# A change to a kernel

A Trainium2 kernel in raw Bass. Each change is traced through the code before it is run; then its result is given, and at the end why.

## The inputs

From the reference program:

~~~python
kernel_name = 'mk_flamingo_gated_d1_seqx_r2_7133c5'
~~~

The reference program's inputs, by name, type and shape:

~~~text
x: float32 [16, 256, 512]
ctx_1024: float32 [16, 256, 512]
g_xattn: float32 [1]
g_ffn: float32 [1]
L0_xattn_igate_kernel: float32 [1536, 8]
L0_xattn_igate_bias: float32 [8]
L0_xattn_fgate_kernel: float32 [1536, 8]
L0_xattn_fgate_bias: float32 [8]
L0_ffn_w_gate: float32 [2048, 512]
L0_ffn_w_up: float32 [2048, 512]
L0_ffn_w_down: float32 [512, 2048]
~~~

## The kernel

This version passes the check below. Parts that the changes do not touch are left out, as marked.

~~~python
from contextlib import ExitStack
import concourse.bass as bass
from concourse import mybir
F32 = mybir.dt.float32
F16 = mybir.dt.float16
BF16 = mybir.dt.bfloat16
ALU = mybir.AluOpType
ACT = mybir.ActivationFunctionType
AX_X = mybir.AxisListType.X
P = 128
MAGIC32 = 12582912.0
MAGIC16 = 1536.0
# ... lines 13 to 18 left out
GATE_K, POST_K, LN2_K = 3, 11, 13
QUANT_K = 6
GATES, CUMSUM, A_ROWS, MAX_COLS = 0, 1, 2, 3
FULL = 4
HEAD_TILES = 2
GATE_TILES = 4
def gated_block(nc, x, ctx_t, ctx_v, small_in, w_gate, w_up, w_down, max_rows, out):
    B, S, D = x.shape
    NH = 8
# ... lines 28 to 30 left out
    KD = D // P
    KF = FF // P
    CH = 512
    NC = FF // CH
    NP = NH // 2
    VW = HD + 1
    LAST = B - 1
    assert T == 2 and KD == 4 and NC == 4 and NH == 8 and KF == 16 and B % 2 == 0
    with ExitStack() as stack:
# ... lines 40 to 43 left out
        def sem(name):
            return stack.enter_context(nc.semaphore(name))
# ... lines 46 to 57 left out
        warm = sb("warm", [P, CH], BF16)
# ... lines 59 to 64 left out
        winv = sb("winv", [P, 3], F32)
        wprod = sb("wprod", [P, 3], F32)
        xs = [sb(f"xs{i}", [P, T, D], F32) for i in range(2)]
# ... lines 68 to 82 left out
        mrow = sb("mrow", [NH, S], F32)
        negm = sb("negm", [P, T, NH], F32)
        enm = [sb(f"enm{i}", [P, T, NH], F32) for i in range(2)]
        dmat = sb("dmat", [P, NH, 3, P], F32)
# ... lines 87 to 96 left out
        yo = ysq
        x2 = [sb(f"x2_{i}", [P, T, D], F32) for i in range(2)]
# ... lines 99 to 117 left out
        hqT = stage[1][:, FF * 3:FF * 3 + FF // 2].bitcast(BF16).rearrange("p (k s) -> p k s", s=P)
        hmax = sb("hmax", [P, T], F32)
        hm1 = sb("hm1", [P, T], F32)
        rhm = sb("rhm", [P, T], F32)
# ... lines 122 to 133 stand in the diff
        asum_done = [sem(f"asum_done{i}") for i in range(2)]
        total_done = sem("total_done")
        winv_step = sem("winv_step")
        w_scaled = [sem(f"w_scaled{m}") for m in range(3)]
        w_low = sem("w_low")
        w_ready = [sem(f"w_ready{m}") for m in range(3)]
        tanh_done = sem("tanh_done")
        x_in = [sem(f"x_in{i}") for i in range(2)]
        ct_in = [sem(f"ct_in{i}") for i in range(2)]
        v_in = [sem(f"v_in{i}") for i in range(2)]
        gp_passed, dve_passed, pe_passed = sem("gp_passed"), sem("dve_passed"), sem("pe_passed")
        stat_step = sem("stat_step")
        rstd_step = sem("rstd_step")
        q_ready = sem("q_ready")
        tp_full = sem("tp_full")
        tp_free = sem("tp_free")
        a_full = [sem(f"a_full{i}") for i in range(2)]
# ... lines 151 to 156 stand in the diff
        enm_ready = sem("enm_ready")
        e_low = sem("e_low")
        e_done = sem("e_done")
        d_ready = sem("d_ready")
        sq_ready = sem("sq_ready")
        post_step = sem("post_step")
        rms_step = sem("rms_step")
        x2_ready = [sem(f"x2_ready{t}") for t in range(T)]
# ... lines 165 to 180 left out
        def at(n, *batches):
            return isinstance(n, int) and n in batches
        ITER = 8
        STEPS = [(b, b + 1 if b < LAST else None, b + 2 if b + 1 < LAST else None) for b in range(B)]
        def bank_order():
            uses = [("column", 0, 0), ("column", 1, 0)] + [("score", 0, kd) for kd in range(KD)] + [("token", 0, 0)]
            for b, n, m in STEPS:
                if n is not None:
                    uses += [("score", n, kd) for kd in range(KD)]
                if b > 0:
                    uses.append(("hidden", b - 1, 1))
                if m is not None:
                    uses.append(("column", m, 0))
                uses.append(("hidden", b, 0))
                if n is not None:
                    uses.append(("token", n, 0))
# ... lines 197 to 203 stand in the diff
                if m is not None:
                    uses += [("gate", m, i) for i in range(4)]
            return {use: k for k, use in enumerate(uses)}
        BANK, ROWS = bank_order(), row_order()
# ... lines 208 to 220 left out
        def row_use(kind, n, i):
            if isinstance(n, int):
                return ROWS[kind, n, i]
            return 2 * NP * n + (ROWS[kind, MID, i] - 2 * NP * MID)
        def gate_use(n, i):
            return row_use("gate", n, i)
        def head_use(n, p):
            return row_use("head", n, p)
        def loads_of(n, par):
            return 8 * (n - par) + 16
        def alone(eng, passed):
            eng.sem_inc(passed, 1)
        PW = FF * D // P // 4
        WINV, WSUM = (3, 6, 11), (1, 4, 9)
# ... lines 235 to 252 left out
        def _(sp):
            sp.dma_start(small[:, :], small_in).then_inc(small_ready, 16)
            def keys(n, par):
                sp.dma_start(xs[par][:, :, :], x[bass.ds(n, 1), :, :].rearrange("o (t p) d -> p (o t) d", p=P)).then_inc(x_in[par], 16)
                sp.dma_start(cT[par][:, :, :], ctx_t[bass.ds(n, 1), :, :].rearrange("o (k p) s -> p (o k) s", p=P)).then_inc(ct_in[par], 16)
            def padded_values(n, par):
                sp.dma_start(values[par][:, :, :, :],
                             ctx_v[bass.ds(n, 1), :, :, :].rearrange("o (t p) h v -> p (o t) h v", p=P)).then_inc(v_in[par], 16)
            def weights(m, w, first, last):
                wv = w.rearrange("(k p) f -> p k f", p=P)
                for i in range(first, last):
                    if m == 2:
                        sp.wait_ge(w_ready[0], i + 1)
                        src = wv[:, KD * i:KD * (i + 1), :]
                    else:
                        src = wv[:, :, CH * i:CH * (i + 1)]
                    sp.dma_start(by_rows(weight_piece(m, i)), src).then_inc(w_in[m][i], 16)
            def load(n, par):
                for t in range(T):
                    sp.wait_ge(x2_ready[t], n - 1)
                keys(n, par)
                padded_values(n, par)
            def spread_max(m, par):
# ... lines 276 to 301 stand in the diff
                if m is not None:
                    spread_max(m, par)
                if m is not None and not at(m, LAST):
                    load(m + 1, 1 - par)
                store(b, 0)
            schedule(sp, step)
            store(LAST, 1)
            for t in range(T):
                sp.wait_ge(out_done[t], 16 * B)
        @block.gpsimd
        def _(gp):
            nc.gpsimd.memset(warm[:, :], 1.0).then_inc(consts, 1)
            nc.gpsimd.memset(ident[:, :], 0.0).then_inc(consts, 1)
            gp.wait_ge(consts, 2)
            nc.gpsimd.affine_select(out=ident[:, :], in_=ident[:, :], compare_op=ALU.not_equal, fill=1.0,
                                    base=0, pattern=[[-1, P]], channel_multiplier=1).then_inc(consts, 1)
            nc.gpsimd.memset(eps_ln[:, :], LN_EPS).then_inc(consts, 1)
            nc.gpsimd.memset(upper[:, :], 1.0).then_inc(consts, 1)
            nc.gpsimd.memset(ones[:, :], 1.0).then_inc(consts, 1)
# ... lines 321 to 330 stand in the diff
                gp.wait_ge(winv_step, WINV[m])
                w = weight_piece(m, i)
                nc.gpsimd.tensor_scalar(w, w, winv[:, m:m + 1], MAGIC32, ALU.mult, ALU.add).then_inc(w_scaled[m], 1)
            def masks(n, p):
                gp.wait_ge(e_done, NP * n + p + 1)
                alone(gp, gp_passed)
                for e in range(2):
                    dv = dmat[:, 2 * p + e, 0:3:2, :]
                    nc.gpsimd.affine_select(out=dv, in_=dv, compare_op=ALU.is_ge, fill=0.0, base=0,
                                            pattern=[[0, 2], [1, P]], channel_multiplier=-1).then_inc(d_ready, 1)
            def residual(n, npar):
                gp.wait_ge(post_step, POST_K * n + 11)
                if not at(n, 0, 1):
                    gp.wait_ge(o_ready, 2 * n - 2)
                nc.gpsimd.tensor_tensor(x2[npar][:, 1, :], yo[:, 1, :], xs[npar][:, 1, :], ALU.add).then_inc(x2_ready[1], 1)
            def token_factor(n, npar):
                gp.wait_ge(ln2_step, LN2_K * n + 10)
                alone(gp, gp_passed)
                nc.gpsimd.tensor_scalar(dd[:, :], am2[:, :], 1.0 / 127.0, 0.0, ALU.mult, ALU.add).then_inc(token_scale, 1)
                gp.wait_ge(token_scale, 3 * n + 1)
                nc.gpsimd.tensor_tensor(dd2[:, :], dd[:, :], dd[:, :], ALU.mult).then_inc(token_scale, 1)
                gp.wait_ge(token_scale, 3 * n + 2)
                if at(n, 0):
                    gp.wait_ge(winv_step, WINV[1] + 2)
                alone(gp, gp_passed)
                nc.gpsimd.tensor_scalar(dd2[:, :], dd2[:, :], wprod[:, 1:2], 0.0, ALU.mult, ALU.add).then_inc(token_scale, 1)
                gp.wait_ge(token_scale, 3 * n + 3)
                nc.gpsimd.tensor_tensor(c3[npar][:, :], dd2[:, :], dd[:, :], ALU.mult).then_inc(c3_ready, 1)
            def hidden_factor(b, t):
                gp.wait_ge(quant_step, QUANT_K * (2 * b + t) + 3)
                if at(b, 0) and t == 0:
# ... lines 362 to 380 stand in the diff
                    masks(n, 1)
                    masks(n, 2)
                    masks(n, 3)
# ... lines 384 to 389 stand in the diff
                    token_factor(n, 1 - par)
                hidden_factor(b, 1)
                if m is not None:
                    masks(m, 0)
            schedule(gp, step)
        @block.scalar
        def _(act):
            act.wait_ge(small_ready, 16)
            nc.scalar.activation(tanhs[:, :], tanhs[:, :], ACT.Tanh).then_inc(tanh_done, 1)
            nc.scalar.preload_act_table_set("natural_log_exp_and_others")
            def magnitudes(m, i, before):
                act.wait_ge(w_in[m][i], 16)
                if before:
                    act.wait_ge(asum_done[1], before)
                nc.scalar.activation(wdT[:, 0:KD, :], by_rows(weight_piece(m, i)), ACT.Abs, accum_out=asum[:, m, i:i + 1]).then_inc(asum_done[1], 1)
            def scale_weight(m, i):
                act.wait_ge(winv_step, WINV[m])
                w = weight_piece(m, i)
                nc.scalar.activation(w, w, ACT.Copy, scale=winv[:, m:m + 1], bias=MAGIC32).then_inc(w_scaled[m], 1)
            def sign_weight(m, i, scaled):
                act.wait_ge(w_scaled[m], scaled)
                nc.scalar.activation(ternary_piece(m, i), by_rows(weight_piece(m, i)), ACT.Sign,
                                     bias=minus_magic[:, :]).then_inc(w_ready[m], 1)
            def relu_square(b, t, c):
                k = 8 * b + 4 * t + c
                act.wait_ge(g_full, k + 1)
                if not (isinstance(k, int) and k < 2):
                    act.wait_ge(h_done, k - 1)
                nc.scalar.activation(relu[:, c % 2, :], gb[c % 2][:, :], ACT.Relu).then_inc(g_free, 1)
                act.wait_ge(g_free, k + 1)
                nc.scalar.activation(relu[:, c % 2, :], relu[:, c % 2, :], ACT.Square).then_inc(r2_ready, 1)
            def columns(m, dst, t):
                act.wait_ge(a_full[t], column_use(m) + 1)
                nc.scalar.activation(dst[:, :, t * P:(t + 1) * P],
                                     ab[t][:, :].rearrange("p (k s) -> p k s", s=P), ACT.Copy).then_inc(a_free[t], 1)
            def hidden_cols(b, t):
                if not (at(b, 0) and t == 0):
                    act.wait_ge(y_full, 2 * b + t)
                act.wait_ge(a_full[0], hidden_use(b, t) + 1)
                nc.scalar.activation(hqT[:, 0:KF // 2, :], abh[0].rearrange("p (k s) -> p k s", s=P), ACT.Copy,
                                     bias=-MAGIC16).then_inc(a_free[0], 1)
            def quantise_high(b, t):
                act.wait_ge(quant_step, QUANT_K * (2 * b + t) + 5)
                nc.scalar.activation(hq[t][:, FF // 2:], h[t][:, FF // 2:FF], ACT.Copy, scale=hqs[:, t:t + 1],
                                     bias=MAGIC16).then_inc(hq_high, 1)
            def tokens(n, npar):
                for t in range(T):
                    act.wait_ge(a_full[t], token_use(n) + 1)
                    nc.scalar.activation(xqT[npar][:, t, :, :], abh[t][:, 0:D].rearrange("p (k s) -> p k s", s=P), ACT.Copy,
                                         bias=-MAGIC16).then_inc(a_free[t], 1)
# ... lines 440 to 447 stand in the diff
                                         bias=a[npar][:, 1, hd:hd + 1], scale=-1.0).then_inc(e_low, 1)
                for e in range(2):
                    hd = 2 * p + e
                    act.wait_ge(e_low, NH * n + hd + 1)
                    dh = dmat[:, hd, 0:2, :].rearrange("p c s -> p (c s)")
                    last = nc.scalar.activation(dh, dh, ACT.Exp, bias=a[npar][:, 0, hd:hd + 1], scale=-1.0)
                last.then_inc(e_done, 1)
            def heads(n, p):
                if p == 0 and not at(n, 0):
                    act.wait_ge(ln2_step, LN2_K * n)
                act.wait_ge(tp_full, FULL * (head_use(n, p) + 1))
                nc.scalar.activation(ysb[:, :, 2 * p:2 * p + 2, :],
                                     tp[:, 0:T * 2 * VW].rearrange("p (t e v) -> p t e v", t=T, e=2),
                                     ACT.Copy).then_inc(tp_free, 1)
            def rstd_of(variances, logs, out_tile, step_sem, base):
                nc.scalar.activation(logs, variances, ACT.Ln, bias=eps_ln[:, :]).then_inc(step_sem, 1)
                act.wait_ge(step_sem, base + 1)
                nc.scalar.activation(out_tile, logs, ACT.Exp, scale=-0.5).then_inc(step_sem, 1)
            def squares(n):
                act.wait_ge(tp_free, head_use(n, NP - 1) + 1)
# ... lines 468 to 470 left out
            def head_rms(n):
                act.wait_ge(post_step, POST_K * n + 8)
                nc.scalar.activation(lz[:, :, :], zz2[:, :, :], ACT.Ln, bias=eps_rms[:, :]).then_inc(rms_step, 1)
                act.wait_ge(rms_step, 2 * n + 1)
                nc.scalar.activation(rz[:, :, :], lz[:, :, :], ACT.Exp, scale=-0.5).then_inc(rms_step, 1)
# ... lines 476 to 478 left out
            def tokens_rstd(n):
                act.wait_ge(ln2_step, LN2_K * n + 4)
                rstd_of(mv2[:, :, 1], lnv2[:, :], rstd2[:, :], ln2_act, 2 * n)
            def quantise_second(n):
                act.wait_ge(ln2_step, LN2_K * n + 12)
                nc.scalar.activation(xq[:, 1, :], xm[:, 1, :], ACT.Copy, scale=qs[:, 1:2], bias=MAGIC16).then_inc(xq_ready, 1)
            def forget_gate(m):
                act.wait_ge(gate_step, GATE_K * m + 1)
                nc.scalar.activation(eabs[:, :, :], nabs[:, :, :], ACT.Exp).then_inc(gate_act, 1)
                act.wait_ge(gate_act, 2 * m + 1)
                nc.scalar.activation(lpe[:, :, :], eabs[:, :, :], ACT.Ln, bias=1.0).then_inc(gate_act, 1)
            act.wait_ge(consts, 4)
# ... lines 491 to 519 stand in the diff
            def step(b, n, m, par):
                npar = 1 - par
                prev = not at(b, 0)
                third = at(b, 0)
                if n is not None:
# ... lines 525 to 536 stand in the diff
                if m is not None:
                    attention_rstd(m)
# ... lines 539 to 551 stand in the diff
                if prev:
                    hidden_cols(b - 1, 1)
                if n is not None:
                    heads(n, 3)
# ... lines 556 to 559 left out
                quantise_high(b, 0)
                if m is not None:
                    forget_gate(m)
# ... lines 563 to 574 stand in the diff
                hidden_cols(b, 0)
                if third:
                    sign_weight(2, 2, 4)
                    sign_weight(2, 3, 4)
                relu_square(b, 1, 2)
                if n is not None:
                    quantise_second(n)
                relu_square(b, 1, 3)
                if n is not None:
                    tokens(n, npar)
                if m is not None:
                    exponentials(m, 0, par)
# ... lines 587 to 590 left out
        def _(dve):
            def weight_scale(m):
                base = WINV[m] - 3
                dve.wait_ge(total_done, m + 1)
                nc.vector.tensor_reduce(wmean[:, m:m + 1], yb[:, 0:4], axis=AX_X, op=ALU.add).then_inc(winv_step, 1)
                dve.wait_ge(winv_step, base + 1)
                nc.vector.tensor_scalar(wmean[:, m:m + 1], wmean[:, m:m + 1], 1.0 / (FF * D), QUANT_EPS,
                                        ALU.mult, ALU.max).then_inc(winv_step, 1)
                dve.wait_ge(winv_step, base + 2)
                nc.vector.reciprocal(winv[:, m:m + 1], wmean[:, m:m + 1]).then_inc(winv_step, 1)
            def magnitudes(m, i):
                dve.wait_ge(w_in[m][i], 16)
                nc.vector.tensor_reduce(asum[:, m, i:i + 1], weight_piece(m, i), axis=AX_X, op=ALU.add,
                                        apply_absolute_value=True).then_inc(asum_done[0], 1)
            def round_weight(i):
                dve.wait_ge(w_scaled[1], i + 1)
                nc.vector.tensor_scalar(ternary_piece(1, i), by_rows(weight_piece(1, i)), MAGIC32, -1.0,
                                        ALU.subtract, ALU.max).then_inc(w_low, 1)
                dve.wait_ge(w_low, i + 1)
                nc.vector.tensor_scalar(ternary_piece(1, i), ternary_piece(1, i), 1.0, None, ALU.min).then_inc(w_ready[1], 1)
            def hidden(b, t, c):
# ... lines 612 to 614 left out
                nc.vector.tensor_tensor(h[t][:, c * CH:(c + 1) * CH], relu[:, c % 2, :], ub[c % 2][:, :],
# ... lines 616 to 683 left out
            def cumulative(m, par):
                dve.wait_ge(tp_full, FULL * (gate_use(m, CUMSUM) + 1))
                cs = tp[:, 0:T * NH].rearrange("p (t g) -> p t g", t=T)
                nc.vector.tensor_copy(csum[:, :, :], cs).then_inc(gate_step, 1)
                nc.vector.tensor_tensor(a[par][:, :, :], gates[:, :, 0:NH], cs, ALU.subtract).then_inc(tp_free, 1)
            def running_max(m, par):
                dve.wait_ge(tp_full, FULL * (gate_use(m, A_ROWS) + 1))
                nc.vector.tensor_tensor_scan(mrow[:, :], tp[0:NH, 0:S], zeros8[:, :], LOWEST,
                                             ALU.max, ALU.add).then_inc(tp_free, 1)
            def negated_max(m):
                dve.wait_ge(tp_full, FULL * (gate_use(m, MAX_COLS) + 1))
                dve.wait_ge(gate_step, GATE_K * (m + 1))
                nc.vector.scalar_tensor_tensor(negm[:, :, :], tp[:, 0:T * NH].rearrange("p (t g) -> p t g", t=T),
                                               -1.0, csum[:, :, :], ALU.mult, ALU.subtract).then_inc(tp_free, 1)
            def weigh(n, hd):
                dve.wait_ge(a_full[hd % 2], score_use(n, hd // 2) + 1)
                dve.wait_ge(d_ready, NH * n + hd + 1)
                dh = dmat[:, hd, :, :].rearrange("p c s -> p (c s)")
                nc.vector.scalar_tensor_tensor(dh, ab[hd % 2][:, 0:3 * P], HD ** -0.5, dh,
                                               ALU.mult, ALU.mult).then_inc(a_free[hd % 2], 1)
# ... lines 704 to 728 left out
            def scale_heads(n):
                dve.wait_ge(rms_step, 2 * n + 2)
                nc.vector.scalar_tensor_tensor(scl[:, :, :], rz[:, :, :], tanhs[:, 0:1], rn[:, :, :],
                                               ALU.mult, ALU.mult).then_inc(post_step, 1)
                dve.wait_ge(post_step, POST_K * n + 9)
                for t in range(T):
                    nc.vector.tensor_tensor(yo[:, t, :].rearrange("p (h d) -> p h d", d=HD), ysb[:, t, :, 0:HD],
                                            scl[:, t, :, None].to_broadcast([P, NH, HD]), ALU.mult).then_inc(post_step, 1)
            def residual(n, npar):
                dve.wait_ge(post_step, POST_K * n + 10)
                if not at(n, 0, 1):
                    dve.wait_ge(o_ready, 2 * n - 3)
                nc.vector.tensor_tensor(x2[npar][:, 0, :], yo[:, 0, :], xs[npar][:, 0, :], ALU.add).then_inc(x2_ready[0], 1)
            def token_stats(n, npar):
                k = LN2_K * n
                for t in range(T):
                    dve.wait_ge(x2_ready[t], n + 1)
                    nc.vector.bn_stats(st2[:, t, :], x2[npar][:, t, :]).then_inc(ln2_step, 1)
                for t in range(T):
                    dve.wait_ge(ln2_step, k + 1 + t)
                    alone(dve, dve_passed)
                    nc.vector.bn_aggr(mv2[:, t, :], st2[:, t, :]).then_inc(ln2_step, 1)
            def token_centres(n, npar):
                k = LN2_K * n
                for t in range(T):
                    dve.wait_ge(ln2_step, k + 3 + t)
                    nc.vector.tensor_scalar(xm[:, t, :], x2[npar][:, t, :], mv2[:, t, 0:1], None, ALU.subtract).then_inc(ln2_step, 1)
                for t in range(T):
                    dve.wait_ge(ln2_step, k + 5 + t)
                    nc.vector.tensor_reduce(amax[:, t:t + 1], xm[:, t, :], axis=AX_X, op=ALU.max,
                                            apply_absolute_value=True).then_inc(ln2_step, 1)
            def quantise_tokens(n):
# ... lines 761 to 765 left out
                if not at(n, 0):
# ... lines 767 to 773 left out
                nc.vector.tensor_scalar(xq[:, 0, :], xm[:, 0, :], qs[:, 0:1], MAGIC16, ALU.mult, ALU.add).then_inc(ln2_step, 1)
            attention_stats(0, 0)
            attention_norm(0, 0)
            dve.wait_ge(q_ready, Q_K)
# ... lines 778 to 836 stand in the diff
                    weigh(n, 7)
                if m is not None:
                    attention_norm(m, par)
                hidden_max(b, 0, 0)
                hidden(b, 0, 3)
                if prev:
# ... lines 843 to 846 left out
                if not prev:
# ... lines 848 to 861 left out
                if n is not None:
                    scale_heads(n)
                if prev:
                    output(b - 1, 1, npar)
                if m is not None:
                    cumulative(m, par)
                if n is not None:
                    residual(n, npar)
                if m is not None:
                    running_max(m, par)
                if n is not None:
                    token_stats(n, npar)
                hidden(b, 1, 0)
                if n is not None:
                    token_centres(n, npar)
# ... lines 877 to 881 left out
                if m is not None:
                    negated_max(m)
# ... lines 884 to 889 left out
            schedule(dve, step)
            hidden_cols(LAST, 1)
            output(LAST, 1, LAST % 2)
# ... lines 893 to 900 stand in the diff
            def chunk(b, t, c, par, first=0, last=2):
                k = 8 * b + 4 * t + c
                if c == 0:
                    pe.wait_ge(a_free[t], token_use(b) + 1)
                for bank, w, full, free, ready in ((gb, wgT, g_full, g_free, w_ready[0]), (ub, wuT, u_full, h_done, w_ready[1]))[first:last]:
                    if at(b, 0) and t == 0:
# ... lines 907 to 909 left out
                    for d in range(KD):
                        last = nc.tensor.matmul(bank[c % 2][:, :], xqT[par][:, t, d, :], w[:, d, c * CH:(c + 1) * CH],
                                                start=(d == 0), stop=(d == KD - 1))
                    last.then_inc(full, 1)
            def hidden_transposes(b, t):
                use = hidden_use(b, t)
                for e in range(2):
# ... lines 917 to 921 left out
                    for s in range(KF // 2):
                        piece = e * KF // 2 + s
                        last = nc.tensor.transpose(abh[e][:, s * P:(s + 1) * P], hq[t][:, piece * P:(piece + 1) * P], identh[:, :])
                    last.then_inc(a_full[e], 1)
            def down(b, t, first, last):
                for c in range(first, last):
                    if c == 0 and not (at(b, 0) and t == 0):
# ... lines 929 to 931 left out
                    if at(b, 0) and t == 0 and c % KD == 0:
                        pe.wait_ge(w_ready[2], c // KD + 1)
                    done = nc.tensor.matmul(yb[:, :], hqT[:, c, :], wdT[:, c, :], start=(c == 0), stop=(c == KF - 1))
                    if c == KF - 1:
                        done.then_inc(y_full, 1)
# ... lines 937 to 942 left out
            def heads_out(n, p, npar):
# ... lines 944 to 947 left out
                for e in range(2):
                    hd = 2 * p + e
                    pe.wait_ge(a_free[e], score_use(n, p) + 1)
                    for block, s, t, first, last in ((0, 0, 0, True, True), (1, 0, 1, True, False), (2, 1, 1, False, True)):
                        for rows in tiles:
                            done = nc.tensor.matmul(tp[rows, (2 * t + e) * VW:(2 * t + e + 1) * VW], dmat[:, hd, block, rows],
# ... lines 954 to 956 left out
            def q_columns(m, par):
                for t in range(T):
                    pe.wait_ge(q_ready, Q_K * m + t + 1)
                    pe.wait_ge(a_free[t], column_use(m))
                    for kd in range(KD):
                        last = nc.tensor.transpose(ab[t][:, kd * P:(kd + 1) * P], q[:, t, kd * P:(kd + 1) * P], ident[:, :])
                    last.then_inc(a_full[t], 1)
            def gate_products(m, par, first, last):
                for j in range(first, min(last, T * 2 * KD)):
                    t, part, kd = j // (2 * KD), j // KD % 2, j % KD
                    if j == 0:
                        pe.wait_ge(tp_free, gate_use(m, GATES))
# ... lines 969 to 975 left out
                    for g in range(GATE_TILES):
                        done = nc.tensor.matmul(tp[width * g:width * (g + 1), t * 2 * NH:(t + 1) * 2 * NH],
                                                src[:, kd, t * P + width * g:t * P + width * (g + 1)], gk[:, row, :],
                                                start=(part == 0 and kd == 0), stop=(part == 1 and kd == KD - 1))
                        if j == T * 2 * KD - 1:
                            done.then_inc(tp_full, FULL // GATE_TILES)
            def cumulative_sum(m):
                pe.wait_ge(gate_step, GATE_K * m + 2)
                pe.wait_ge(tp_free, gate_use(m, CUMSUM))
                nc.tensor.matmul(tp[:, 0:T * NH], upper[:, :], logf[:, :, :].rearrange("p t g -> p (t g)"), start=True, stop=False)
                nc.tensor.matmul(tp[:, NH:2 * NH], ones[:, :], logf[:, 0, :], start=False, stop=True).then_inc(tp_full, FULL)
            def a_rows(m, par):
                pe.wait_ge(tp_free, gate_use(m, CUMSUM) + 1)
                for t in range(T):
                    last = nc.tensor.transpose(tp[0:NH, t * P:(t + 1) * P], a[par][:, t, :], ident[:, :])
                last.then_inc(tp_full, FULL)
            def max_columns(m):
                pe.wait_ge(tp_free, gate_use(m, MAX_COLS))
                alone(pe, pe_passed)
                for t in range(T):
                    last = nc.tensor.transpose(tp[:, t * NH:(t + 1) * NH], mrow[:, t * P:(t + 1) * P], ident[0:NH, 0:NH])
                last.then_inc(tp_full, FULL)
            def token_columns(n):
                for t in range(T):
                    if t == 0:
                        pe.wait_ge(ln2_step, LN2_K * n + 13)
                    else:
                        pe.wait_ge(xq_ready, n + 1)
                    pe.wait_ge(a_free[t], token_use(n))
# ... lines 1005 to 1035 stand in the diff
            scores(0, 4, 0)
            scores(0, 5, 0)
            heads_out(0, 1, 0)
            scores(0, 6, 0)
# ... lines 1040 to 1048 stand in the diff
                prev = not at(b, 0)
                chunk(b, 0, 0, par)
                if n is not None:
                    scores(n, 0, npar)
# ... lines 1053 to 1068 left out
                if prev:
                    hidden_transposes(b - 1, 1)
                else:
                    weight_total(2)
# ... lines 1073 to 1076 left out
                if prev:
# ... lines 1078 to 1080 left out
                if prev:
# ... lines 1082 to 1102 left out
def kernel(**inputs):
# ... lines 1104 to 1108 left out
    heads = laid["L0_xattn_igate_bias"].shape[0]
# ... lines 1110 to 1129 left out
~~~

## The check

Each version is built for the chip and then run in the instruction-level simulator with its race detector on. The run must end, and the outputs must be finite and agree with the reference within bounds. A version can fail by a data race, a semaphore race, a deadlock, NaN or inf, wrong values, a read of memory that it has not written, or a refusal by the build. The simulator fills memory that was never written with NaN and refuses most reads of bytes that still belong to an earlier tile.

## Change 1, to the kernel above

~~~diff
--- before.py
+++ after.py
@@ -122,12 +122,14 @@
         hqs = sb("hqs", [P, T], F32)
         dq = sb("dq", [P, T], F32)
         hq = [sb(f"hq{t}", [P, FF], F16) for t in range(T)]
+        pick = hq[0][0:NH, :].bitcast(F32)
         gb = [psum(f"gb{i}", [P, CH], F32) for i in range(2)]
         ub = [psum(f"ub{i}", [P, CH], F32) for i in range(2)]
         yb = psum("yb", [P, D], F32)
         tp = psum("tp", [P, 512], F32)
         ab = [psum(f"ab{i}", [P, 512], F32) for i in range(2)]
         abh = [ab[i][:, :].bitcast(F16) for i in range(2)]
+        spread_rows = [gb[0], gb[1], ub[0], ub[1]]
         w_in = [[sem(f"w_in{m}_{i}") for i in range(4)] for m in range(3)]
         small_ready = sem("small_ready")
         consts = sem("consts")
@@ -151,6 +153,7 @@
         a_free = [sem(f"a_free{i}") for i in range(2)]
         gate_step = sem("gate_step")
         gate_act = sem("gate_act")
+        rows_spread = sem("rows_spread")
         max_stored = sem("max_stored")
         max_in = sem("max_in")
         sp_passed = sem("sp_passed")
@@ -197,7 +200,8 @@
             uses.append(("hidden", LAST, 1))
             return {use: k for k, use in enumerate(uses)}
         def row_order():
-            uses = [("gate", m, i) for m in range(2) for i in range(4)] + [("head", 0, p) for p in range(NP)]
+            uses = [("gate", 0, i) for i in range(4)] + [("gate", 1, GATES)] + [("head", 0, p) for p in range(NP)]
+            uses += [("gate", 1, i) for i in range(1, 4)]
             for b, n, m in STEPS:
                 if n is not None:
                     uses += [("head", n, p) for p in range(NP)]
@@ -276,26 +280,27 @@
                 sp.wait_ge(tp_free, gate_use(m, A_ROWS) + 1)
                 alone(sp, sp_passed)
                 sp.dma_start(max_rows[par], mrow[:, :]).then_inc(max_stored, 16)
-                sp.wait_ge(max_stored, 16 * m + 16)
+                sp.wait_ge(max_stored, 16 * m)
                 alone(sp, sp_passed)
-                if not at(m, 0):
-                    sp.wait_ge(tp_full, FULL * (head_use(m - 1, NP - 1) + 1))
-                    alone(sp, sp_passed)
+                sp.wait_ge(tp_full, FULL * (head_use(m - 1, NP - 1) + 1))
+                alone(sp, sp_passed)
                 sp.dma_start(dmat[:, :, 0:2, :],
                              max_rows[par:par + 1].to_broadcast([P, NH, S]).rearrange("p h (c s) -> p h c s", c=2)).then_inc(max_in, 16)
             def store(b, t):
                 sp.wait_ge(o_ready, 2 * b + t + 1)
                 sp.dma_start(out[bass.ds(b, 1), t * P:(t + 1) * P, :].rearrange("o p d -> p (o d)"), ot[t][:, :]).then_inc(out_done[t], 16)
-            for n in range(2):
-                keys(n, n)
-            weights(0, w_gate, 0, 4)
+            keys(0, 0)
+            weights(0, w_gate, 0, 1)
+            keys(1, 1)
+            weights(0, w_gate, 1, 2)
             padded_values(0, 0)
-            spread_max(0, 0)
+            weights(0, w_gate, 2, 4)
             weights(1, w_up, 0, 4)
             padded_values(1, 1)
             spread_max(1, 1)
-            weights(2, w_down, 0, 4)
+            weights(2, w_down, 0, 2)
             load(2, 0)
+            weights(2, w_down, 2, 4)
             def step(b, n, m, par):
                 if not at(b, 0):
                     store(b - 1, 1)
@@ -321,10 +326,14 @@
             nc.gpsimd.memset(zeros8[:, :], 0.0).then_inc(consts, 1)
             nc.gpsimd.memset(eps_rms[:, :], RMS_EPS).then_inc(consts, 1)
             nc.gpsimd.memset(minus_magic[:, :], -MAGIC32).then_inc(consts, 1)
-            gp.wait_ge(consts, 9)
+            nc.gpsimd.memset(pick[:, :], 0.0).then_inc(consts, 1)
+            gp.wait_ge(consts, 10)
             nc.gpsimd.affine_select(out=upper[:, :], in_=upper[:, :], compare_op=ALU.is_ge, fill=0.0,
                                     base=0, pattern=[[1, P]], channel_multiplier=-1).then_inc(consts, 1)
             nc.gpsimd.tensor_copy(identh[:, :], ident[:, :]).then_inc(consts, 1)
+            by_head = pick[:, :].rearrange("p (h c) -> p h c", h=NH)
+            nc.gpsimd.affine_select(out=by_head, in_=by_head, compare_op=ALU.not_equal, fill=1.0,
+                                    base=0, pattern=[[-1, NH], [0, P]], channel_multiplier=1).then_inc(consts, 1)
             gp.wait_ge(small_ready, 16)
             nc.gpsimd.tensor_tensor(gk[:, KD:2 * KD, :], gk[:, KD:2 * KD, :], gk[:, 2 * KD:3 * KD, :], ALU.add).then_inc(consts, 1)
             def scale_weight(m, i):
@@ -362,19 +371,14 @@
                     gp.wait_ge(winv_step, WINV[2] + 1)
                 alone(gp, gp_passed)
                 nc.gpsimd.tensor_scalar(dq[:, t:t + 1], hm1[:, t:t + 1], wprod[:, 2:3], 0.0, ALU.mult, ALU.add).then_inc(dq_ready, 1)
-            scale_weight(0, 0)
-            masks(0, 0)
-            masks(0, 1)
-            scale_weight(0, 1)
-            masks(0, 2)
-            masks(0, 3)
-            scale_weight(0, 2)
-            scale_weight(0, 3)
+            for p in range(NP):
+                masks(0, p)
+            for i in range(4):
+                scale_weight(0, i)
             scale_weight(1, 0)
-            residual(0, 0)
+            token_factor(0, 0)
             for i in range(1, 4):
                 scale_weight(1, i)
-            token_factor(0, 0)
             masks(1, 0)
             def step(b, n, m, par):
                 if n is not None:
@@ -384,6 +388,7 @@
                 if at(b, 0):
                     scale_weight(2, 0)
                     scale_weight(2, 1)
+                    scale_weight(2, 2)
                 hidden_factor(b, 0)
                 if n is not None:
                     residual(n, 1 - par)
@@ -440,8 +445,20 @@
             def exp_minus_max(n, npar):
                 act.wait_ge(tp_free, gate_use(n, MAX_COLS) + 1)
                 nc.scalar.activation(enm[npar][:, :, :], negm[:, :, :], ACT.Exp).then_inc(enm_ready, 1)
+            def first_exponentials(p):
+                act.wait_ge(rows_spread, p + 1)
+                for e in range(2):
+                    hd = 2 * p + e
+                    nc.scalar.activation(dmat[:, hd, 2, :], spread_rows[p][:, e * S + P:(e + 1) * S], ACT.Exp,
+                                         bias=a[0][:, 1, hd:hd + 1], scale=-1.0).then_inc(e_low, 1)
+                for e in range(2):
+                    hd = 2 * p + e
+                    last = nc.scalar.activation(dmat[:, hd, 0:2, :].rearrange("p c s -> p (c s)"),
+                                                spread_rows[p][:, e * S:(e + 1) * S], ACT.Exp,
+                                                bias=a[0][:, 0, hd:hd + 1], scale=-1.0)
+                last.then_inc(e_done, 1)
             def exponentials(n, p, npar):
-                act.wait_ge(max_in, 16 * n + 16)
+                act.wait_ge(max_in, 16 * n)
                 for e in range(2):
                     hd = 2 * p + e
                     nc.scalar.activation(dmat[:, hd, 2, :], dmat[:, hd, 1, :], ACT.Exp,
@@ -491,29 +508,32 @@
             attention_rstd(0)
             for t in range(T):
                 columns(0, qT[0], t)
+            magnitudes(0, 0, 0)
+            forget_gate(0)
             attention_rstd(1)
-            forget_gate(0)
-            magnitudes(0, 0, 0)
             for t in range(T):
                 columns(1, qT[1], t)
+            first_exponentials(0)
             exp_minus_max(0, 0)
+            first_exponentials(1)
             forget_gate(1)
+            first_exponentials(2)
+            heads(0, 0)
+            first_exponentials(3)
+            heads(0, 1)
             magnitudes(0, 2, 1)
-            for p in range(NP):
-                exponentials(0, p, 0)
-            magnitudes(1, 0, 2)
-            heads(0, 0)
-            heads(0, 1)
-            magnitudes(1, 2, 3)
             heads(0, 2)
             heads(0, 3)
             squares(0)
+            magnitudes(1, 0, 2)
+            magnitudes(1, 2, 3)
+            head_rms(0)
+            magnitudes(1, 3, 4)
             sign_weight(0, 0, 1)
-            head_rms(0)
+            tokens_rstd(0)
             sign_weight(0, 1, 2)
-            tokens_rstd(0)
+            sign_weight(0, 2, 3)
             quantise_second(0)
-            sign_weight(0, 2, 3)
             tokens(0, 0)
             sign_weight(0, 3, 4)
             exponentials(1, 0, 1)
@@ -525,12 +545,12 @@
                     exponentials(n, 1, npar)
                 relu_square(b, 0, 0)
                 if third:
-                    magnitudes(2, 0, 4)
+                    magnitudes(2, 0, 5)
                 if n is not None:
                     exponentials(n, 2, npar)
                 relu_square(b, 0, 1)
                 if third:
-                    magnitudes(2, 1, 5)
+                    magnitudes(2, 1, 6)
                 if n is not None:
                     heads(n, 0)
                     exponentials(n, 3, npar)
@@ -539,13 +559,11 @@
                 if prev:
                     quantise_high(b - 1, 1)
                 else:
-                    magnitudes(2, 2, 6)
+                    magnitudes(2, 2, 7)
                 relu_square(b, 0, 2)
                 if n is not None:
                     heads(n, 1)
                     exp_minus_max(n, npar)
-                if third:
-                    magnitudes(2, 3, 7)
                 relu_square(b, 0, 3)
                 if n is not None:
                     heads(n, 2)
@@ -563,12 +581,11 @@
                 if n is not None:
                     head_rms(n)
                 if third:
-                    scale_weight(2, 2)
                     scale_weight(2, 3)
-                    sign_weight(2, 0, 4)
+                    sign_weight(2, 0, 2)
                 relu_square(b, 1, 0)
                 if third:
-                    sign_weight(2, 1, 4)
+                    sign_weight(2, 1, 3)
                 relu_square(b, 1, 1)
                 if n is not None:
                     tokens_rstd(n)
@@ -778,59 +795,66 @@
             attention_stats(1, 1)
             gates_in(0)
             log_forget(0)
+            cumulative(0, 0)
             attention_norm(1, 1)
-            cumulative(0, 0)
             running_max(0, 0)
             negated_max(0)
             magnitudes(0, 1)
             gates_in(1)
+            weigh(0, 0)
+            weigh(0, 1)
             log_forget(1)
-            cumulative(1, 1)
-            dve.wait_ge(max_stored, 16)
-            running_max(1, 1)
-            dve.wait_ge(enm_ready, 1)
-            negated_max(1)
+            for hd in range(2, NH):
+                weigh(0, hd)
             magnitudes(0, 3)
             weight_scale(0)
-            for hd in range(4):
-                weigh(0, hd)
+            cumulative(1, 1)
             magnitudes(1, 1)
-            for hd in range(4, NH):
-                weigh(0, hd)
-            magnitudes(1, 3)
+            dve.wait_ge(rows_spread, NP)
+            running_max(1, 1)
             normaliser(0, 0)
             head_squares(0)
             mean_squares(0)
+            dve.wait_ge(enm_ready, 1)
+            negated_max(1)
+            dve.wait_ge(tanh_done, 1)
+            scale_heads(0)
+            residual(0, 0)
+            dve.wait_ge(post_step, POST_K)
+            nc.vector.tensor_tensor(x2[0][:, 1, :], yo[:, 1, :], xs[0][:, 1, :], ALU.add).then_inc(x2_ready[1], 1)
+            token_stats(0, 0)
+            token_centres(0, 0)
             weight_scale(1)
             dve.wait_ge(winv_step, WINV[1])
             nc.vector.tensor_tensor(wprod[:, 0:1], wmean[:, 0:1], wmean[:, 0:1], ALU.mult).then_inc(winv_step, 1)
             dve.wait_ge(winv_step, WINV[1] + 1)
             nc.vector.tensor_tensor(wprod[:, 1:2], wprod[:, 0:1], wmean[:, 1:2], ALU.mult).then_inc(winv_step, 1)
             dve.wait_ge(winv_step, WINV[1] + 2)
-            dve.wait_ge(tanh_done, 1)
-            scale_heads(0)
-            residual(0, 0)
-            token_stats(0, 0)
-            token_centres(0, 0)
             quantise_tokens(0)
-            for i in range(4):
-                round_weight(i)
+            round_weight(0)
+            round_weight(1)
             def step(b, n, m, par):
                 npar = 1 - par
                 prev = not at(b, 0)
                 if n is not None:
                     weigh(n, 0)
                     weigh(n, 1)
+                if not prev:
+                    round_weight(2)
                 hidden(b, 0, 0)
                 if m is not None:
                     attention_stats(m, par)
                 if n is not None:
                     weigh(n, 2)
                     weigh(n, 3)
+                if not prev:
+                    round_weight(3)
                 hidden(b, 0, 1)
                 if n is not None:
                     weigh(n, 4)
                     weigh(n, 5)
+                if not prev:
+                    magnitudes(2, 3)
                 hidden(b, 0, 2)
                 if n is not None:
                     weigh(n, 6)
@@ -893,8 +917,8 @@
         @block.tensor
         def _(pe):
             def weight_total(m):
-                pe.wait_ge(asum_done[0], (2, 4, 4)[m])
-                pe.wait_ge(asum_done[1], (2, 4, 8)[m])
+                pe.wait_ge(asum_done[0], (2, 3, 4)[m])
+                pe.wait_ge(asum_done[1], (2, 5, 8)[m])
                 if m > 0:
                     pe.wait_ge(winv_step, WSUM[m - 1])
                 nc.tensor.matmul(yb[:, 0:4], ones[:, :], asum[:, m, :], start=True, stop=True).then_inc(total_done, 1)
@@ -1005,31 +1029,34 @@
                     for kd in range(KD):
                         last = nc.tensor.transpose(abh[t][:, kd * P:(kd + 1) * P], xq[:, t, kd * P:(kd + 1) * P], identh[:, :])
                     last.then_inc(a_full[t], 1)
-            def keep_warm(count):
+            def spread_max(p):
+                for e in range(2):
+                    hd = 2 * p + e
+                    done = nc.tensor.matmul(spread_rows[p][:, e * S:(e + 1) * S], pick[:, hd * P:(hd + 1) * P], mrow[:, :],
+                                            start=True, stop=True)
+                done.then_inc(rows_spread, 1)
+            def keep_warm(count, bank):
                 for _ in range(count):
-                    nc.tensor.matmul(ub[1][:, :], warm[:, 0:P], warm[:, :], start=True, stop=True)
+                    nc.tensor.matmul(bank[:, :], warm[:, 0:P], warm[:, :], start=True, stop=True)
             pe.wait_ge(consts, 1)
-            keep_warm(16)
-            pe.wait_ge(consts, 12)
+            keep_warm(16, yb)
+            pe.wait_ge(consts, 14)
             gate_products(0, 0, 0, KD)
             q_columns(0, 0)
             gate_products(0, 0, KD, T * 2 * KD)
-            keep_warm(4)
+            keep_warm(4, yb)
             cumulative_sum(0)
-            keep_warm(1)
+            keep_warm(1, yb)
             a_rows(0, 0)
             q_columns(1, 1)
+            pe.wait_ge(tp_free, gate_use(0, A_ROWS) + 1)
+            for p in range(NP):
+                spread_max(p)
             max_columns(0)
             gate_products(1, 1, 0, T * 2 * KD)
-            keep_warm(4)
-            cumulative_sum(1)
-            keep_warm(1)
-            a_rows(1, 1)
             scores(0, 0, 0)
             scores(0, 1, 0)
-            max_columns(1)
-            keep_warm(6)
-            weight_total(0)
+            keep_warm(4, yb)
             scores(0, 2, 0)
             scores(0, 3, 0)
             heads_out(0, 0, 0)
@@ -1040,9 +1067,14 @@
             scores(0, 7, 0)
             heads_out(0, 2, 0)
             heads_out(0, 3, 0)
-            keep_warm(6)
+            weight_total(0)
+            cumulative_sum(1)
+            a_rows(1, 1)
+            keep_warm(12, ub[1])
+            max_columns(1)
+            keep_warm(16, ub[1])
             weight_total(1)
-            keep_warm(24)
+            keep_warm(16, ub[1])
             token_columns(0)
             def step(b, n, m, par):
                 npar = 1 - par
~~~

### Trace

1. Hunks in order.
 - `pick` aliases `hq[0][0:NH, :]` as F32. `spread_rows` names banks gb0, gb1, ub0, ub1.
 - New semaphore `rows_spread`.
 - `row_order` puts head rows of batch 0 before gate rows 1..3 of batch 1.
 - SP: `max_stored` wait becomes 16*m, the `at(m, 0)` guard goes, loads are reordered.
 - GpSimd: builds `pick`, consts rise by 2; masks, `scale_weight` and `token_factor` are reordered; `scale_weight(2, 2)` moves here.
 - ACT: `first_exponentials`, max_in wait 16*n, new prologue order, `magnitudes` counts 5, 6, 7, sign waits 2 and 3.
 - DVE: prologue reordered, batch-0 residual for t=1, rounds 2 and 3 and `magnitudes(2, 3)` moved into the step.
 - PE: `weight_total` counts, `spread_max(p)`, `keep_warm` bank, new prologue order.

2. `pick` shape and values. 2048 F16 elements are 4096 bytes, so 1024 F32 = NH*P. The select computes p - h and fills 1.0 where it is zero, so `pick[:, hd*P:(hd+1)*P]` has ones only in row hd. The product with `mrow` [8, 256] gives row hd on all 128 partitions. Two outputs of 256 F32 fill one 2 KiB bank. The second start=True clears written-bits but not data, as the Trainium skill's PSUM page says, so the first half survives.

3. Consts count: 10 memsets and selects before `gp.wait_ge(consts, 10)` (ident memset and select included), then upper, identh, pick, gk make 14. PE waits 14. The old totals were 9 and 12, so the counts agree. Is `pick` overwritten while PE reads it? `hq[0]` is first quantised in the step; DVE has passed `dve.wait_ge(rows_spread, NP)` and ACT `rows_spread` 4 by then. No overlap.

4. Rows. New numbering: gate 0 is 0..3, (gate,1,GATES) 4, heads 5..8, gate 1 remainder 9..11. PE issues gate 0, `gate_products(1)`, four `heads_out`, `cumulative_sum(1)`, `a_rows(1)`, `max_columns(1)`: the same order. tp_free reaches 4 by `negated_max(0)`, 5 by `gates_in(1)`, 9 by ACT heads, then 10, 11, 12. Each release follows its own tp_full, so the mixed engines are ordered here. The total remains 12, so steady-state numbers hold.

5. `mrow`. PE waits tp_free 3 (`gate_use(0, A_ROWS) + 1`) before spreading. DVE overwrites it in `running_max(1)` after rows_spread 4, and `max_columns(0)` was awaited by `negated_max(0)`. `negm` is protected by enm_ready 1. SP for m=1: tp_free 11, store gives max_stored 16 = 16*1, tp_full FULL*9 covers PE's last `dmat` read of batch 0, max_in 16 matches `exponentials(1, ...)`. The removed `dve.wait_ge(max_stored, 16)` guarded a batch-0 store that no longer exists.

6. Spread banks. ACT reads bank p after rows_spread p+1; PE goes on to a different bank. The next writer of ub[1] is `keep_warm(12, ub[1])`, after `heads_out(0, 3)`, whose a_free wait follows `weigh(0, 7)`, d_ready 8 and e_done 4, hence the last ACT read. gb[0] is rewritten by `chunk`, behind `a_free[t]` from ACT tokens. Closed. yb: warming stops before `weight_total(0)`, and `weight_total(1)` waits winv_step 1.

7. Deadlock, prologue. ACT: `first_exponentials(0)`, `exp_minus_max(0)` (tp_free 4, DVE already there), fe(1), `forget_gate(1)` (gate_step 4 from `gates_in(1)`, before any weigh), fe(2), heads(0,0) needs weigh 0, 1 and e_done 1. fe(3) follows; `heads_out(0, 1)` needs only e_done 2. DVE `weight_scale(0)` waits for PE after `heads_out(0, 3)`; all weighs are earlier. `weight_total(1)` needs asum_done[1] 5, after `head_rms(0)`, which needs post_step 8 from `mean_squares(0)`; DVE reaches that without total 2. GpSimd `token_factor(0, 0)` needs ln2_step 10 and winv_step 8; both are produced before DVE's `round_weight(1)` needs GpSimd. No cycle.

8. Magnitude counts. ACT: (0,0),(0,2) give 2; (1,0),(1,2),(1,3) give 5; (2,0..2) give 8. DVE: (0,1),(0,3) 2; (1,1) 3; (2,3) 4. The pairs (2,3,4) and (2,5,8) match, and each wait sees one engine's increments only.

9. Residual for t=1 on DVE: `post_step` 11 awaited; x2_ready[1] becomes 1. GpSimd's increment for batch 1 comes after post_step 22, later than DVE's own wait. Ordered.

10. `w_scaled[2]`. GpSimd increments it three times (pieces 0, 1, 2); ACT's `scale_weight(2, 3)` increments it once. Both wait only for `winv_step` 11. Neither waits for the other. ACT then waits `act.wait_ge(w_scaled[m], scaled)` with scaled = 2 for piece 0 and 3 for piece 1. Value 2 can be {gp0, gp1} or {gp0, ACT3}; value 3 can be {gp0, gp1, gp2} or {gp0, gp1, ACT3}.

11. Does the data survive? ACT contributes at most one, so 2 implies gp0 and 3 implies gp1: the pieces read are scaled either way. Does ACT's position fix its increment? `scale_weight(2, 3)` precedes in FIFO, but its increment fires on completion and nothing orders it against GpSimd's second or third. So the wait is met by different increments on different timings. The old waits were 4, the full total, which only one set can meet; pieces 2 and 3 still use 4. No printed line restores an order for 2 and 3.

12. wdT scratch. `sign_weight(2, 0)` overwrites the region that `magnitudes(2, 2, 7)` writes; winv_step 11 follows asum_done[1] 8, so that is ordered. SP's `weights(2, 2, 4)` waits w_ready[0] 3 and 4, and `load(2, 0)` waits x2_ready 1; both are reached before ACT needs w_in[2][2].

13. Rounds 2 and 3 precede `hidden(b, 0, 0)` and `hidden(b, 0, 1)` on DVE. PE's interleaving around lines 1053 to 1068 is left out, so only the printed order is judged: no cycle shows.

14. Weighing. Values, bank reuse and progress all hold. The one fault in the printed lines is the pair of waits on `w_scaled[2]` at 2 and 3 with unordered increments from two engines, present on every schedule in batch 0's step, although harmless to the data. A detector of semaphore races is expected to report it; a pass remains possible if it accepts such counts.

Verdict before the run: it fails with a semaphore race (chance of passing: 36 in 100).

### Result

The version failed with a semaphore race.

~~~text
SemaphoreRace: Activation (I-793) waits for semaphore $120 w_scaled2 >= 2, which can be met by Pool (I-333) (incremented it to 1), Pool (I-335) (incremented it to 2) and also by Pool (I-333) (incremented it to 1), Activation (I-791) (incremented it to 4): on hardware the wait may pass after either.
~~~

## Trying a fix

Step 10 found this fault: the message's wait for `w_scaled2` >= 2 is `sign_weight(2, 0, 2)`, and Activation (I-791) is `scale_weight(2, 3)`, unordered against Pool's second increment. The wait at 3 shares it. Both waits must precede the Activation increment and count Pool's alone.

~~~diff
--- before.py
+++ after.py
@@ -582,9 +582,9 @@
                     head_rms(n)
                 if third:
-                    scale_weight(2, 3)
-                    sign_weight(2, 0, 2)
+                    sign_weight(2, 0, 1)
                 relu_square(b, 1, 0)
                 if third:
-                    sign_weight(2, 1, 3)
+                    sign_weight(2, 1, 2)
+                    scale_weight(2, 3)
                 relu_square(b, 1, 1)
                 if n is not None:
~~~

The waits at 1 and 2 can be met only by Pool's ordered increments, since Activation adds its own after both. Pieces 2 and 3 still wait for the full total of 4. Pool's wait for `winv_step` 11 also orders the first sign after the scratch writes in `wdT`. No wait cycle is added in the printed lines. The remaining risk is a second fault, in left-out lines or the reordered prologue, that the first one hid. Chance of passing: 80 in 100.

The patched version passed the check.

The pass confirms that these counts were the only fault the check met in this version; the patched version was not run on a chip. The patch cures it, and gives up ACT's earlier scaling of piece 3, now behind `relu_square(b, 1, 0)` and two signs. "Both waits must precede the Activation increment" is too strong: a separate semaphore for ACT's scaling would also do.

## Why change 1 failed

An increment that a wait did not count is safe when it is ordered after the wait, or after the increments that the wait counted; here ACT's was neither. That different increments may not meet one wait comes from the message and the check. Before the change both waits stood at 4, the full total. By the counts, a chip's data would be safe even in the failing version. Not run on a chip.

The trace in hindsight. The trace's verdict was right, and for the real cause. Step 10 decided it, and step 11 added why the old value 4 was safe and why the data survives. Recounting `consts` (10, then 14), the `tp_free` rows (5, 9, 12), the `asum_done` totals and `max_in` 16 turns up no error. Step 13 rested on left-out PE lines and said so. The result settles the doubt in step 14 whether such counts are accepted: they are not. The pass of the patched version agrees with the closures in steps 2 to 9 and 12 within the simulator.

To carry over. When a change lowers a wait on a semaphore that two unordered engines increment, or moves one of its increments, list every set of increments that can reach the awaited value. One set is left by the full total, by a semaphore per engine that only its compute instructions increment, or by ordering the other engine's increment after the wait or after the increments that the wait counts.
